# Earlier start of the first FFN gate/up chunks: the attention-to-FFN hand-over is reordered on the tensor, scalar, vector and GpSimd engines

A Trainium2 kernel in raw Bass, reviewed for correctness before it was run.

## The reference

~~~python
import numpy as np
import jax
import jax.numpy as jnp
def _softmax(x, axis=-1):
    return jax.nn.softmax(x, axis=axis)
def _gelu(x):
    return jax.nn.gelu(x, approximate=True)
def _silu(x):
    return jax.nn.silu(x)
def _sigmoid(x):
    return jax.nn.sigmoid(x)
def _layernorm(x, axis=-1, eps=1e-05):
    m = jnp.mean(x, axis=axis, keepdims=True)
    v = jnp.var(x, axis=axis, keepdims=True)
    return (x - m) / jnp.sqrt(v + eps)
def _scatter_add(tgt, idx, src, axis=0):
    return tgt.at[idx].add(src)
def _segment_sum(src, seg, n):
    return jax.ops.segment_sum(src, seg, n)
kernel_name = 'mk_seq_postln_d1_jaxref_r8_68060a'
def setup_inputs(seed: int=0):
    np.random.seed(seed)
    _w = jnp.asarray
    def _L0_attn_setup():
        import math
        import jax, jax.numpy as jnp
        import numpy as np
        D, DK, DV = (128, 128, 128)
        B, S = (4, 256)
        key = jax.random.key(seed)
        ks = jax.random.split(key, 4)
        std_qk = math.sqrt(2.0 / (D + DK))
        std_v = math.sqrt(2.0 / (D + DV))
        return {'X': jax.random.normal(ks[0], (B, S, D), dtype=jnp.float32), 'W_q': jax.random.normal(ks[1], (D, DK), dtype=jnp.float32) * std_qk, 'W_k': jax.random.normal(ks[2], (D, DK), dtype=jnp.float32) * std_qk, 'W_v': jax.random.normal(ks[3], (D, DV), dtype=jnp.float32) * std_v, 'b_q': jnp.zeros((DK,), dtype=jnp.float32), 'b_k': jnp.zeros((DK,), dtype=jnp.float32), 'b_v': jnp.zeros((DV,), dtype=jnp.float32)}
    _L0_attn_in = _L0_attn_setup()
    def _L0_ffn_setup():
        import jax, jax.numpy as jnp
        import numpy as np
        D_IN, D_HID = (128, 512)
        def _ternary(key, shape):
            return jax.random.randint(key, shape, -1, 2).astype(jnp.float32)
        def _tlin(x, w, s):
            return jnp.einsum('bsi,oi->bso', x, w) * s
        key = jax.random.key(seed)
        ks = jax.random.split(key, 12)
        inv = lambda fan: 1.0 / np.sqrt(fan).astype(np.float32)
        return {'x': jax.random.normal(ks[0], (4, 256, D_IN), dtype=jnp.float32), 'w1_w': _ternary(ks[1], (D_HID, D_IN)), 'w1_s': jax.random.uniform(ks[2], (D_HID,), dtype=jnp.float32) * inv(D_IN), 'w2_w': _ternary(ks[3], (D_HID, D_IN)), 'w2_s': jax.random.uniform(ks[4], (D_HID,), dtype=jnp.float32) * inv(D_IN), 'h1_w': _ternary(ks[5], (D_HID, D_HID)), 'h1_s': jax.random.uniform(ks[6], (D_HID,), dtype=jnp.float32) * inv(D_HID), 'h2_w': _ternary(ks[7], (D_HID, D_HID)), 'h2_s': jax.random.uniform(ks[8], (D_HID,), dtype=jnp.float32) * inv(D_HID), 'w3_w': _ternary(ks[9], (D_IN, D_HID)), 'w3_s': jax.random.uniform(ks[10], (D_IN,), dtype=jnp.float32) * inv(D_HID)}
    _L0_ffn_in = _L0_ffn_setup()
    _d = {'L0_attn_X': _L0_attn_in['X'], 'L0_attn_W_q': _L0_attn_in['W_q'], 'L0_attn_W_k': _L0_attn_in['W_k'], 'L0_attn_W_v': _L0_attn_in['W_v'], 'L0_attn_b_q': _L0_attn_in['b_q'], 'L0_attn_b_k': _L0_attn_in['b_k'], 'L0_attn_b_v': _L0_attn_in['b_v'], 'L0_ffn_w1_w': _L0_ffn_in['w1_w'], 'L0_ffn_w1_s': _L0_ffn_in['w1_s'], 'L0_ffn_w2_w': _L0_ffn_in['w2_w'], 'L0_ffn_w2_s': _L0_ffn_in['w2_s'], 'L0_ffn_h1_w': _L0_ffn_in['h1_w'], 'L0_ffn_h1_s': _L0_ffn_in['h1_s'], 'L0_ffn_h2_w': _L0_ffn_in['h2_w'], 'L0_ffn_h2_s': _L0_ffn_in['h2_s'], 'L0_ffn_w3_w': _L0_ffn_in['w3_w'], 'L0_ffn_w3_s': _L0_ffn_in['w3_s']}
    _x0 = _d['L0_attn_X']
    _d['L0_attn_X'] = jax.random.normal(jax.random.fold_in(jax.random.key(seed), 1), (2, 1024, 128), dtype=_x0.dtype)
    del _x0
    return _d
def reference(L0_attn_X, L0_attn_W_q, L0_attn_W_k, L0_attn_W_v, L0_attn_b_q, L0_attn_b_k, L0_attn_b_v, L0_ffn_w1_w, L0_ffn_w1_s, L0_ffn_w2_w, L0_ffn_w2_s, L0_ffn_h1_w, L0_ffn_h1_s, L0_ffn_h2_w, L0_ffn_h2_s, L0_ffn_w3_w, L0_ffn_w3_s):
    def _L0_attn_ref(X, W_q, W_k, W_v, b_q, b_k, b_v):
        import math
        import jax, jax.numpy as jnp
        import numpy as np
        D, DK, DV = (128, 128, 128)
        B, S = (4, 256)
        scale = 1.0 / math.sqrt(DK)
        Q = X @ W_q + b_q
        K = X @ W_k + b_k
        V = X @ W_v + b_v
        A = jnp.einsum('bsd,btd->bst', Q, K) * scale
        A = jax.nn.softmax(A, axis=2)
        return jnp.einsum('bst,btv->bsv', A, V)
    def _L0_ffn_ref(x, w1_w, w1_s, w2_w, w2_s, h1_w, h1_s, h2_w, h2_s, w3_w, w3_s):
        import jax, jax.numpy as jnp
        import numpy as np
        D_IN, D_HID = (128, 512)
        def _ternary(key, shape):
            return jax.random.randint(key, shape, -1, 2).astype(jnp.float32)
        def _tlin(x, w, s):
            return jnp.einsum('bsi,oi->bso', x, w) * s
        h = jax.nn.silu(_tlin(x, w1_w, w1_s)) * _tlin(x, w2_w, w2_s)
        h = jax.nn.gelu(_tlin(h, h1_w, h1_s), approximate=False)
        h = jax.nn.gelu(_tlin(h, h2_w, h2_s), approximate=False)
        return _tlin(h, w3_w, w3_s)
    x = L0_attn_X
    x = _layernorm(x + _L0_attn_ref(x, L0_attn_W_q, L0_attn_W_k, L0_attn_W_v, L0_attn_b_q, L0_attn_b_k, L0_attn_b_v), axis=-1)
    x = _layernorm(x + _L0_ffn_ref(x, L0_ffn_w1_w, L0_ffn_w1_s, L0_ffn_w2_w, L0_ffn_w2_s, L0_ffn_h1_w, L0_ffn_h1_s, L0_ffn_h2_w, L0_ffn_h2_s, L0_ffn_w3_w, L0_ffn_w3_s), axis=-1)
    return x
_drawn_inputs = setup_inputs
def setup_inputs(seed=0):
    import zlib
    import numpy as np
    out = dict(_drawn_inputs(seed))
    spreads = {'L0_attn_b_q': (0.0, 0.8), 'L0_attn_b_k': (0.0, 0.8), 'L0_attn_b_v': (0.0, 0.1)}
    factors = {'L0_ffn_w1_w': 8.0,
     'L0_ffn_w1_s': 8.0,
     'L0_ffn_w2_w': 8.0,
     'L0_ffn_w2_s': 8.0,
     'L0_ffn_h1_w': 8.0,
     'L0_ffn_h1_s': 8.0,
     'L0_ffn_h2_w': 8.0,
     'L0_ffn_h2_s': 8.0,
     'L0_ffn_w3_w': 8.0,
     'L0_ffn_w3_s': 8.0}
    for name, (base, spread) in spreads.items():
        noise = np.random.default_rng([zlib.crc32(name.encode()), seed]).standard_normal(out[name].shape)
        drawn = base * np.exp(spread * noise) if base else spread * noise
        out[name] = jnp.asarray(drawn.astype(out[name].dtype))
    for name, factor in factors.items():
        out[name] = (out[name] * factor).astype(out[name].dtype)
    return out
~~~

## The kernel before

This version passed the check below.

~~~python
from contextlib import ExitStack
import concourse.bass as bass
from concourse import mybir
F32 = mybir.dt.float32
F32R = mybir.dt.float32r
ALU = mybir.AluOpType
ACT = mybir.ActivationFunctionType
AX = mybir.AxisListType
P = 128
B, S, D = 2, 1024, 128
HID = 512
TILE = 512
NT = B * S // TILE
STEPS = B * S // P
PAIRS = STEPS // 2
KB = S // P
HC = HID // P
SCALE = D ** -0.5
EPS = 1e-5
W1, W2, W3, H1, H2 = 0, 1, 2, 3, 3 + HC
WCH = H2 + HC
RAW_SLOTS = 4
BUFS = 2
BQ, BK, S1, S2, HS1, HS2, S3 = 0, 1, 2, 2 + HC, 2 + 2 * HC, 2 + 3 * HC, 2 + 4 * HC
VECS = S3 + 1
def build(nc, xT, x, wqkv, bv, vecs, wffn, eye, out):
    with ExitStack() as ctx:
        def sb(name, shape, dt):
            return ctx.enter_context(nc.sbuf_tensor(name, shape, dt))
        def ps(name, shape):
            return ctx.enter_context(nc.psum_tensor(name, shape, F32))
        def sem(name):
            return ctx.enter_context(nc.semaphore(name))
        arena_a = sb("arena_a", [P, 16384], F32R)
        arena_b = sb("arena_b", [P, 5888], F32R)
        arena_c = sb("arena_c", [P, 6144], F32)
        pt_r = arena_a[:, 0:4096].rearrange("p (a k q) -> p a k q", a=2, k=KB)
        pt_l = arena_a[:, 4096:8192].rearrange("p (a k q) -> p a k q", a=2, k=KB)
        k_r = arena_a[:, 8192:10240]
        k_l = arena_a[:, 10240:12288]
        v_r = arena_a[:, 12288:14336].rearrange("p (n d) -> p n d", d=D)
        v_l = arena_a[:, 14336:16384].rearrange("p (n d) -> p n d", d=D)
        h1_r = arena_a[:, 0:2048].rearrange("p (c n) -> p c n", c=HC)
        h1_l = arena_a[:, 2048:4096].rearrange("p (c n) -> p c n", c=HC)
        h2_r = arena_a[:, 4096:6144].rearrange("p (c n) -> p c n", c=HC)
        h2_l = arena_a[:, 6144:8192].rearrange("p (c n) -> p c n", c=HC)
        xt_r = arena_b[:, 0:2048]
        xt_l = arena_b[:, 2048:4096]
        q_r = arena_b[:, 4096:4608].rearrange("p (a q) -> p a q", a=2)
        q_l = arena_b[:, 4608:5120].rearrange("p (a q) -> p a q", a=2)
        w_r = arena_b[:, 5120:5504].rearrange("p (w d) -> p w d", w=3)
        w_l = arena_b[:, 5504:5888].rearrange("p (w d) -> p w d", w=3)
        xt32 = arena_c[:, 0:2048]
        q32 = arena_c[:, 2048:4096]
        probs = arena_c[:, 4096:6144].rearrange("p (a k) -> p a k", a=2)
        tanh_g = arena_c[:, 0:1024].rearrange("p (a n) -> p a n", a=BUFS)
        u32 = arena_c[:, 1024:2048].rearrange("p (a n) -> p a n", a=BUFS)
        h0_32 = arena_c[:, 2048:3072].rearrange("p (a n) -> p a n", a=BUFS)
        yT = arena_c[:, 3072:3584]
        z = arena_c[:, 3584:4096].rearrange("p (j d) -> p j d", d=D)
        h32 = arena_c[:, 4096:6144].rearrange("p (a n) -> p a n", a=2 * BUFS)
        h0_r = sb("h0_r", [P, HC, TILE], F32R)
        h0_l = sb("h0_l", [P, HC, TILE], F32R)
        xn = sb("xn", [P, STEPS, D], F32)
        oT = sb("oT", [P, 2, 256], F32)
        attn = sb("attn", [P, 2, 2, D], F32)
        raw = sb("raw", [P, RAW_SLOTS, 512], F32)
        wf_r = sb("wf_r", [P, WCH, 512], F32R)
        wf_l = sb("wf_l", [P, WCH, 512], F32R)
        w32 = sb("w32", [P, 3, D], F32)
        bvb = sb("bvb", [P, D], F32)
        vec = sb("vec", [P, VECS], F32)
        bqs = sb("bqs", [P, 1], F32)
        half_s1 = sb("half_s1", [P, HC], F32)
        half_s1s2 = sb("half_s1s2", [P, HC], F32)
        ident = sb("ident", [P, P], F32)
        negmax = sb("negmax", [P, STEPS], F32)
        rowsum = sb("rowsum", [P, STEPS], F32)
        rinv = sb("rinv", [P, STEPS], F32)
        bn6 = sb("bn6", [P, 4, 6], F32)
        mv1 = sb("mv1", [P, STEPS, 2], F32)
        rstd1 = sb("rstd1", [P, STEPS], F32)
        mv2 = sb("mv2", [P, 4, 2], F32)
        rstd2 = sb("rstd2", [P, 4], F32)
        low_abs = sb("low_abs", [P, 512], F32)
        low_sum = sb("low_sum", [P, WCH], F32)
        low_flag = sb("low_flag", [1, 1], mybir.dt.int32)
        ones = sb("ones", [P, 1], F32)
        mhalf = sb("mhalf", [P, 4], F32)
        eps = sb("eps", [P, 4], F32)
        psum = ps("psum", [P, 8 * TILE])
        bank = [psum[:, TILE * i:TILE * (i + 1)] for i in range(8)]
        score = [psum[:, 2 * TILE * i:2 * TILE * (i + 1)] for i in range(2)]
        pt_ps = [bank[4], bank[5]]
        pv_ps, misc_ps = bank[6], bank[7]
        gate_ps, up_ps = bank[0], bank[1]
        h2_ps, h1_ps = [bank[2], bank[3]], [bank[4], bank[5]]
        y_ps, yn_ps = bank[6], bank[7]
        x1T_ps = [bank[3] if p in (PAIRS - 3, PAIRS - 2) else misc_ps for p in range(PAIRS)]
        xT_in = [sem(f"xT_in{t}") for t in range(NT)]
        wqkv_in, small_in, x_in, eye_in, out_stored = (
            sem("wqkv_in"), sem("small_in"), sem("x_in"), sem("eye_in"), sem("out_stored"))
        raw_in = [sem(f"raw_in{n}") for n in range(RAW_SLOTS)]
        wqkv_r, wqkv_l, bqs_ok = sem("wqkv_r"), sem("wqkv_l"), sem("bqs_ok")
        xT_r, xT_l = sem("xT_r"), sem("xT_l")
        k_done, q_done, v_done = sem("k_done"), sem("q_done"), sem("v_done")
        kr_ok, kl_ok, q32_ok = sem("kr_ok"), sem("kl_ok"), sem("q32_ok")
        v32_ok, vr_ok, vl_ok = sem("v32_ok"), sem("vr_ok"), sem("vl_ok")
        qr_ok, ql_ok = sem("qr_ok"), sem("ql_ok")
        s_done, max_ok, exp_ok, rinv_ok = sem("s_done"), sem("max_ok"), sem("exp_ok"), sem("rinv_ok")
        pt_done, ptr_ok, ptl_ok = sem("pt_done"), sem("ptr_ok"), sem("ptl_ok")
        pv_done, oT_ok, back_done, attn_ok = sem("pv_done"), sem("oT_ok"), sem("back_done"), sem("attn_ok")
        resid_ok, bn1_ok, mv1_ok = sem("resid_ok"), sem("bn1_ok"), sem("mv1_ok")
        var1_ok, rstd1_ok, centre1_ok, x1_ok = sem("var1_ok"), sem("rstd1_ok"), sem("centre1_ok"), sem("x1_ok")
        x1T_done, x1Tr_ok, x1Tl_ok = sem("x1T_done"), sem("x1Tr_ok"), sem("x1Tl_ok")
        wfr_ok, wfl_ok, consts_ok = sem("wfr_ok"), sem("wfl_ok"), sem("consts_ok")
        low_sum_ok, low_all, low_flag_ok = sem("low_sum_ok"), sem("low_all"), sem("low_flag_ok")
        half_s_ok, gate_done, up_done = sem("half_s_ok"), sem("gate_done"), sem("up_done")
        tanh_ok, u_ok = sem("tanh_ok"), sem("u_ok")
        h0_ok, h0r_ok, h0l_dve, h0l_pool = sem("h0_ok"), sem("h0r_ok"), sem("h0l_dve"), sem("h0l_pool")
        h1_done, h1r_ok, h1f_ok, h1l_ok = sem("h1_done"), sem("h1r_ok"), sem("h1f_ok"), sem("h1l_ok")
        h2_done, h2r_ok, h2f_ok, h2l_ok = sem("h2_done"), sem("h2r_ok"), sem("h2f_ok"), sem("h2l_ok")
        y_done, yT_ok, yn_done = sem("y_done"), sem("yT_ok"), sem("yn_done")
        z_ok, bn2_ok, mv2_ok, var2_ok, rstd2_ok, out_ok = (
            sem("z_ok"), sem("bn2_ok"), sem("mv2_ok"), sem("var2_ok"), sem("rstd2_ok"), sem("out_ok"))
        block = ctx.enter_context(nc.Block())
        @block.sync
        def _(sp):
            sp.sem_inc(out_stored, 16)
            sp.dma_start(w32[:], wqkv).then_inc(wqkv_in, 16)
            for t in range(NT):
                sp.dma_start(xt32[:, TILE * t:TILE * (t + 1)], xT[:, TILE * t:TILE * (t + 1)]).then_inc(xT_in[t], 16)
                if t == 0:
                    sp.dma_start(vec[:], vecs).then_inc(small_in, 16)
                    sp.dma_start(bvb[:], bv.broadcast_to([P, D])).then_inc(small_in, 16)
            sp.dma_start(ident[:], eye).then_inc(eye_in, 16)
            sp.dma_start(xn[:], x).then_inc(x_in, 16)
            for n in range(WCH):
                if n >= RAW_SLOTS:
                    sp.wait_ge(wfl_ok, n - RAW_SLOTS + 1)
                sp.dma_start(raw[:, n % RAW_SLOTS, :], wffn[:, n, :]).then_inc(raw_in[n % RAW_SLOTS], 16)
            with sp.Fori(0, NT) as t:
                sp.wait_ge(out_ok, t + 1)
                sp.dma_start(out[:, bass.ts(t, 4), :], z).then_inc(out_stored, 16)
            sp.wait_ge(out_stored, 16 * NT + 16)
        @block.tensor
        def _(pe):
            pe.sem_inc(h2_done, 1)
            pe.sem_inc(y_done, 1)
            pe.sem_inc(yn_done, 1)
            def split_product(dst, lhs, rhs, first, last):
                (ar, al), (br, bl) = lhs, rhs
                nc.tensor.matmul(dst, ar, br, start=first, stop=False)
                nc.tensor.matmul(dst, ar, bl, start=False, stop=False)
                return nc.tensor.matmul(dst, al, br, start=False, stop=last)
            def wcol(w):
                return w_r[:, w, :], w_l[:, w, :]
            pe.wait_ge(wqkv_l, 1)
            for t in range(NT):
                cols = slice(TILE * t, TILE * (t + 1))
                pe.wait_ge(xT_l, t + 1)
                split_product(bank[t], wcol(1), (xt_r[:, cols], xt_l[:, cols]), True, True).then_inc(k_done, 1)
                split_product(bank[4 + t], wcol(0), (xt_r[:, cols], xt_l[:, cols]), True, True).then_inc(q_done, 1)
            def scores(s):
                p, b = s // 2, s // 2 % 2
                q = slice(P * (s % 2), P * (s % 2) + P)
                pe.wait_ge(ql_ok, p + 1)
                if s == 0:
                    pe.wait_ge(kl_ok, 2)
                if s == 1:
                    pe.wait_ge(kl_ok, 4)
                if s >= 2:
                    pe.wait_ge(exp_ok, s - 1)
                for h in range(S // TILE):
                    keys = slice(S * b + TILE * h, S * b + TILE * (h + 1))
                    last = split_product(score[s % 2][:, TILE * h:TILE * (h + 1)],
                                         (q_r[:, p % 2, q], q_l[:, p % 2, q]),
                                         (k_r[:, keys], k_l[:, keys]), True, True)
                last.then_inc(s_done, 1)
            def turn_probs(s):
                pe.wait_ge(exp_ok, s + 1)
                for h in range(2):
                    if s == 0:
                        pe.wait_ge(v32_ok, h + 1)
                    else:
                        pe.wait_ge(ptl_ok, 2 * s - 1 + h)
                    for k in range(4):
                        last = nc.tensor.transpose(pt_ps[h][:, P * k:P * (k + 1)],
                                                   probs[:, s % 2, P * (4 * h + k):P * (4 * h + k + 1)], ident[:])
                    last.then_inc(pt_done, 1)
            def weigh_values(p, h):
                b = p % 2
                pe.wait_ge(ptl_ok, 4 * p + 3 + h)
                if h == 0:
                    if p < 2:
                        pe.wait_ge(vl_ok, 2 * p + 2)
                    if p == 0:
                        pe.wait_ge(v32_ok, 3)
                    else:
                        pe.wait_ge(oT_ok, p)
                for k in range(4 * h, 4 * h + 4):
                    last = split_product(pv_ps[:, 0:256], (v_r[:, KB * b + k, :], v_l[:, KB * b + k, :]),
                                         (pt_r[:, p % 2, k, :], pt_l[:, p % 2, k, :]), k == 0, k == KB - 1)
                if h == 1:
                    last.then_inc(pv_done, 1)
            def turn_back(p):
                pe.wait_ge(oT_ok, p + 1)
                if p == 0:
                    pe.wait_ge(v32_ok, 4)
                if p >= 2:
                    pe.wait_ge(x1Tl_ok, p - 1 if p < PAIRS - 1 else p - 2)
                if p:
                    pe.wait_ge(attn_ok, p)
                for u in range(2):
                    last = nc.tensor.transpose(misc_ps[:, D * u:D * (u + 1)], oT[:, p % 2, P * u:P * (u + 1)], ident[:])
                last.then_inc(back_done, 1)
            def turn_x1(p):
                pe.wait_ge(x1_ok, p + 1)
                if x1T_ps[p] is misc_ps:
                    pe.wait_ge(attn_ok, min(p + 2, PAIRS))
                if p and p != PAIRS - 3:
                    pe.wait_ge(x1Tl_ok, p)
                for u in range(2):
                    last = nc.tensor.transpose(x1T_ps[p][:, P * u:P * (u + 1)], xn[:, 2 * p + u, :], ident[:])
                last.then_inc(x1T_done, 1)
            scores(0)
            scores(1)
            for t in range(NT):
                pe.wait_ge(q32_ok, t + 1)
                for n in range(4):
                    blk = slice(TILE * t + P * n, TILE * t + P * (n + 1))
                    last = split_product(bank[4 + t][:, D * n:D * (n + 1)], (xt_r[:, blk], xt_l[:, blk]), wcol(2), True, True)
                last.then_inc(v_done, 1)
            pe.wait_ge(eye_in, 16)
            def attention_step(s):
                if s < STEPS:
                    turn_probs(s)
                if s + 2 < STEPS:
                    scores(s + 2)
                if s >= 4 and s % 2 == 0:
                    turn_back((s - 4) // 2)
                if s >= 2:
                    weigh_values((s - 2) // 2, s % 2)
                if s >= 7 and s % 2 == 1:
                    turn_x1((s - 7) // 2)
            for s in range(STEPS - 3):
                attention_step(s)
            pe.wait_ge(exp_ok, STEPS - 2)
            pe.wait_ge(low_sum_ok, WCH)
            pe.wait_ge(consts_ok, 3)
            nc.tensor.matmul(bank[2][0:1, 0:WCH], ones[:], low_sum[:], start=True, stop=True).then_inc(low_all, 1)
            turn_probs(STEPS - 3)
            pe.wait_ge(low_flag_ok, 1)
            scores(STEPS - 1)
            weigh_values(PAIRS - 3, 1)
            turn_x1(PAIRS - 5)
            has_low = pe.value_load(low_flag[0:1, 0:1], min_val=0, max_val=2**31 - 1)
            def rest(low):
                def ffn_product(dst, lhs, rhs, first, last):
                    (ar, al), (br, bl) = lhs, rhs
                    nc.tensor.matmul(dst, ar, br, start=first, stop=False)
                    if low:
                        nc.tensor.matmul(dst, al, br, start=False, stop=False)
                    return nc.tensor.matmul(dst, ar, bl, start=False, stop=last)
                def gated(t, c):
                    feats = slice(P * c, P * (c + 1))
                    cols = bass.ts(t, TILE)
                    pe.wait_ge(u_ok, HC * t + c + BUFS)
                    ffn_product(gate_ps, (wf_r[:, W1, feats], wf_l[:, W1, feats]),
                                (xt_r[:, cols], xt_l[:, cols]), True, True).then_inc(gate_done, 1)
                    pe.wait_ge(h0_ok, HC * t + c + 1)
                    ffn_product(up_ps, (wf_r[:, W2, feats], wf_l[:, W2, feats]),
                                (xt_r[:, cols], xt_l[:, cols]), True, True).then_inc(up_done, 1)
                def hidden1(t, c):
                    pe.wait_ge(h1f_ok, HC * t + c + 1)
                    for k in range(HC):
                        if c == 0:
                            pe.wait_ge(h0l_dve if k % 2 else h0l_pool, 2 * t + k // 2 + 2)
                        last = ffn_product(h1_ps[c % 2], (wf_r[:, H1 + k, P * c:P * (c + 1)], wf_l[:, H1 + k, P * c:P * (c + 1)]),
                                           (h0_r[:, k, :], h0_l[:, k, :]), k == 0, k == HC - 1)
                    last.then_inc(h1_done, 1)
                def hidden2(t, c):
                    pe.wait_ge(h2f_ok, HC * t + c + 1)
                    for k in range(HC):
                        if c == 0:
                            pe.wait_ge(h1l_ok, HC * t + k + 1 + BUFS)
                        last = ffn_product(h2_ps[c % 2], (wf_r[:, H2 + k, P * c:P * (c + 1)], wf_l[:, H2 + k, P * c:P * (c + 1)]),
                                           (h1_r[:, k, :], h1_l[:, k, :]), k == 0, k == HC - 1)
                    last.then_inc(h2_done, 1)
                def project(t):
                    pe.wait_ge(yT_ok, t + 1)
                    for k in range(HC):
                        pe.wait_ge(h2l_ok, HC * t + k + 1 + BUFS)
                        last = ffn_product(y_ps, (wf_r[:, W3, P * k:P * (k + 1)], wf_l[:, W3, P * k:P * (k + 1)]),
                                           (h2_r[:, k, :], h2_l[:, k, :]), k == 0, k == HC - 1)
                    last.then_inc(y_done, 1)
                def turn_y(t):
                    pe.wait_ge(yT_ok, t + 2)
                    pe.wait_ge(z_ok, t + 1)
                    for j in range(4):
                        last = nc.tensor.transpose(yn_ps[:, D * j:D * (j + 1)], yT[:, P * j:P * (j + 1)], ident[:])
                    last.then_inc(yn_done, 1)
                pe.wait_ge(x1Tl_ok, 2)
                turn_probs(STEPS - 2)
                turn_back(PAIRS - 3)
                gated(0, 0)
                weigh_values(PAIRS - 2, 0)
                turn_probs(STEPS - 1)
                gated(0, 1)
                weigh_values(PAIRS - 2, 1)
                turn_x1(PAIRS - 4)
                gated(0, 2)
                turn_back(PAIRS - 2)
                weigh_values(PAIRS - 1, 0)
                gated(0, 3)
                weigh_values(PAIRS - 1, 1)
                turn_x1(PAIRS - 3)
                hidden1(0, 0)
                turn_back(PAIRS - 1)
                hidden1(0, 1)
                turn_x1(PAIRS - 2)
                def tile(t, first=False, last=False):
                    if not last:
                        gated(t + 1, 0)
                    hidden1(t, 2)
                    if not last:
                        gated(t + 1, 1)
                    hidden1(t, 3)
                    if not last:
                        gated(t + 1, 2)
                    if first:
                        turn_x1(PAIRS - 1)
                    hidden2(t, 0)
                    if first:
                        pe.wait_ge(x1Tl_ok, PAIRS - 1)
                    hidden2(t, 1)
                    if not last:
                        gated(t + 1, 3)
                    hidden2(t, 2)
                    hidden2(t, 3)
                    if not last:
                        hidden1(t + 1, 0)
                    project(t)
                    if not last:
                        hidden1(t + 1, 1)
                    if first:
                        pe.wait_ge(x1Tl_ok, PAIRS)
                    turn_y(t)
                tile(0, first=True)
                with pe.Fori(1, NT - 1) as t:
                    tile(t)
                tile(NT - 1, last=True)
            with pe.If(has_low != 0):
                rest(True)
            with pe.Else():
                rest(False)
        @block.scalar
        def _(act):
            for s in (h1f_ok, h2f_ok):
                act.sem_inc(s, BUFS)
            act.sem_inc(yT_ok, 1)
            for t in range(NT):
                act.wait_ge(xT_in[t], 16)
                nc.scalar.copy(xt_r[:, TILE * t:TILE * (t + 1)], xt32[:, TILE * t:TILE * (t + 1)]).then_inc(xT_r, 1)
            act.wait_ge(small_in, 32)
            act.wait_ge(bqs_ok, 1)
            for t in range(NT):
                cols = slice(TILE * t, TILE * (t + 1))
                act.wait_ge(k_done, t + 1)
                nc.scalar.activation(k_r[:, cols], bank[t], ACT.Identity, bias=vec[:, BK:BK + 1]).then_inc(kr_ok, 1)
                act.wait_ge(q_done, t + 1)
                nc.scalar.activation(q32[:, cols], bank[4 + t], ACT.Identity, bias=bqs[:], scale=SCALE).then_inc(q32_ok, 1)
            def soften(s):
                act.wait_ge(max_ok, s + 1)
                if s >= 2:
                    act.wait_ge(pt_done, 2 * s - 2)
                nc.scalar.activation(probs[:, s % 2, :], score[s % 2], ACT.Exp, bias=negmax[:, s:s + 1],
                                     accum_out=rowsum[:, s:s + 1]).then_inc(exp_ok, 1)
            def round_v(t):
                act.wait_ge(v32_ok, t + 1)
                nc.scalar.copy(v_r[:, 4 * t:4 * t + 4, :], xt32[:, TILE * t:TILE * (t + 1)].rearrange("p (n d) -> p n d", d=D)).then_inc(vr_ok, 1)
            def round_probs(s, h):
                p = s // 2
                act.wait_ge(pt_done, 2 * s + h + 1)
                if p >= 2:
                    act.wait_ge(pv_done, p - 1)
                nc.scalar.copy(pt_r[:, p % 2, 4 * h:4 * h + 4, P * (s % 2):P * (s % 2) + P],
                               pt_ps[h].rearrange("p (k q) -> p k q", q=P)).then_inc(ptr_ok, 1)
            def sum_low(n):
                act.wait_ge(wfl_ok, n + 1)
                if n:
                    act.wait_ge(low_sum_ok, n)
                nc.scalar.activation(low_abs[:], wf_l[:, n, :].bitcast(F32), ACT.Abs, scale=2.0 ** 64,
                                     accum_out=low_sum[:, n:n + 1]).then_inc(low_sum_ok, 1)
            def take_oT(p):
                act.wait_ge(pv_done, p + 1)
                if p >= 2:
                    act.wait_ge(back_done, p - 1)
                nc.scalar.copy(oT[:, p % 2, :], pv_ps[:, 0:256]).then_inc(oT_ok, 1)
            def divide(p):
                act.wait_ge(back_done, p + 1)
                act.wait_ge(rinv_ok, p + 1)
                if p >= 2:
                    act.wait_ge(resid_ok, p - 1)
                for u in range(2):
                    last = nc.scalar.activation(attn[:, p % 2, u, :], misc_ps[:, D * u:D * (u + 1)], ACT.Identity,
                                                scale=rinv[:, 2 * p + u:2 * p + u + 1])
                last.then_inc(attn_ok, 1)
            def round_x1(p):
                act.wait_ge(x1T_done, p + 1)
                nc.scalar.copy(xt_r[:, 256 * p:256 * (p + 1)], x1T_ps[p][:, 0:256]).then_inc(x1Tr_ok, 1)
            def tanh_gate(t, c):
                act.wait_ge(gate_done, HC * t + c + 1)
                act.wait_ge(u_ok, HC * t + c + 1)
                nc.scalar.activation(tanh_g[:, c % 2, :], gate_ps, ACT.Tanh, scale=half_s1[:, c:c + 1]).then_inc(tanh_ok, 1)
            def round_h0(t, c):
                act.wait_ge(h0_ok, HC * t + c + 2)
                nc.scalar.copy(h0_r[:, c, :], h0_32[:, c % 2, :]).then_inc(h0r_ok, 1)
            soften(0)
            round_v(0)
            round_v(1)
            for s in range(STEPS + 2):
                if s >= 4 and s % 2 == 0:
                    take_oT((s - 4) // 2)
                if s >= 5 and s % 2 == 1:
                    divide((s - 5) // 2)
                if s >= 8 and s % 2 == 0:
                    round_x1((s - 8) // 2)
                if s < STEPS:
                    round_probs(s, 0)
                    round_probs(s, 1)
                if s + 1 < STEPS:
                    soften(s + 1)
                if s == 0:
                    round_v(2)
                    round_v(3)
                if 2 <= s < 2 + WCH:
                    sum_low(s - 2)
                if s == STEPS - 2:
                    act.wait_ge(half_s_ok, 2)
                    tanh_gate(0, 0)
                if s == STEPS - 1:
                    tanh_gate(0, 1)
                    round_h0(0, 0)
                if s == STEPS:
                    tanh_gate(0, 2)
                    round_h0(0, 1)
                    tanh_gate(0, 3)
                    round_h0(0, 2)
            round_h0(0, 3)
            take_oT(PAIRS - 1)
            round_x1(PAIRS - 3)
            def gelu(t, c, psum, done, value, scale, dst_r, r_ok, f_ok, l_ok, slot):
                act.wait_ge(done, value)
                nc.scalar.activation(dst_r[:, c, :], psum[c % 2], ACT.Gelu, scale=vec[:, scale + c:scale + c + 1]).then_inc(r_ok, 1)
                act.wait_ge(l_ok, HC * t + c + 1)
                nc.scalar.activation(h32[:, slot + c % 2, :], psum[c % 2], ACT.Gelu, scale=vec[:, scale + c:scale + c + 1]).then_inc(f_ok, 1)
            def gelu1(t, c):
                if c == 0:
                    act.wait_ge(h2_done, HC * t + 1)
                gelu(t, c, h1_ps, h1_done, HC * t + c + 1, HS1, h1_r, h1r_ok, h1f_ok, h1l_ok, 0)
            def gelu2(t, c):
                if c == 0:
                    act.wait_ge(y_done, t + 1)
                gelu(t, c, h2_ps, h2_done, HC * t + c + 2, HS2, h2_r, h2r_ok, h2f_ok, h2l_ok, 2)
            def take_y(t):
                act.wait_ge(y_done, t + 2)
                act.wait_ge(yn_done, t + 1)
                nc.scalar.activation(yT, y_ps, ACT.Identity, scale=vec[:, S3:S3 + 1]).then_inc(yT_ok, 1)
            nc.scalar.preload_act_table(ACT.Gelu)
            gelu1(0, 0)
            divide(PAIRS - 1)
            gelu1(0, 1)
            round_x1(PAIRS - 2)
            def tile(t, first=False, last=False):
                if not last:
                    tanh_gate(t + 1, 0)
                gelu1(t, 2)
                if not last:
                    tanh_gate(t + 1, 1)
                gelu1(t, 3)
                if not last:
                    tanh_gate(t + 1, 2)
                    round_h0(t + 1, 0)
                    round_h0(t + 1, 1)
                if first:
                    round_x1(PAIRS - 1)
                gelu2(t, 0)
                gelu2(t, 1)
                if not last:
                    round_h0(t + 1, 2)
                    tanh_gate(t + 1, 3)
                gelu2(t, 2)
                if not last:
                    round_h0(t + 1, 3)
                gelu2(t, 3)
                if not last:
                    gelu1(t + 1, 0)
                take_y(t)
                if not last:
                    gelu1(t + 1, 1)
            tile(0, first=True)
            with act.Fori(1, NT - 1) as t:
                tile(t)
            tile(NT - 1, last=True)
        @block.vector
        def _(dve):
            for s in (u_ok, h1l_ok, h2l_ok):
                dve.sem_inc(s, BUFS)
            for s in (h0_ok, h0l_dve, z_ok):
                dve.sem_inc(s, 1)
            dve.wait_ge(wqkv_in, 16)
            nc.vector.tensor_copy(w_r, w32[:]).then_inc(wqkv_r, 1)
            dve.wait_ge(wqkv_r, 1)
            nc.vector.tensor_tensor(w_l, w32[:], w_r.bitcast(F32), ALU.subtract).then_inc(wqkv_l, 1)
            def split_xT(t):
                cols = slice(TILE * t, TILE * (t + 1))
                dve.wait_ge(xT_r, t + 1)
                nc.vector.tensor_tensor(xt_l[:, cols], xt32[:, cols], xt_r[:, cols].bitcast(F32), ALU.subtract).then_inc(xT_l, 1)
            def split_k(t):
                cols = slice(TILE * t, TILE * (t + 1))
                dve.wait_ge(kr_ok, t + 1)
                nc.vector.scalar_tensor_tensor(out=k_l[:, cols], in0=bank[t], scalar=vec[:, BK:BK + 1],
                                               in1=k_r[:, cols].bitcast(F32), op0=ALU.add, op1=ALU.subtract).then_inc(kl_ok, 1)
            split_xT(0)
            dve.wait_ge(small_in, 32)
            nc.vector.tensor_scalar(bqs[:], vec[:, BQ:BQ + 1], SCALE, None, ALU.mult).then_inc(bqs_ok, 1)
            for t in range(1, NT):
                split_xT(t)
            for t in range(NT):
                split_k(t)
            nc.vector.tensor_scalar(half_s1[:], vec[:, S1:S1 + HC], 0.5, None, ALU.mult).then_inc(half_s_ok, 1)
            dve.wait_ge(half_s_ok, 1)
            nc.vector.tensor_tensor(half_s1s2[:], half_s1[:], vec[:, S2:S2 + HC], ALU.mult).then_inc(half_s_ok, 1)
            def row_max(s):
                dve.wait_ge(s_done, s + 1)
                nc.vector.tensor_reduce(negmax[:, s:s + 1], score[s % 2], AX.X, ALU.max, negate=True).then_inc(max_ok, 1)
            def bias_v(t):
                dve.wait_ge(v_done, t + 1)
                dst = xt32[:, TILE * t:TILE * (t + 1)].rearrange("p (n d) -> p n d", d=D)
                src = bank[4 + t].rearrange("p (n d) -> p n d", d=D)
                nc.vector.tensor_tensor(dst, src, bvb[:].unsqueeze(1).broadcast_to([P, 4, D]), ALU.add).then_inc(v32_ok, 1)
            def split_probs(s, h):
                p = s // 2
                dve.wait_ge(ptr_ok, 2 * s + h + 1)
                q = slice(P * (s % 2), P * (s % 2) + P)
                nc.vector.tensor_tensor(pt_l[:, p % 2, 4 * h:4 * h + 4, q], pt_ps[h].rearrange("p (k q) -> p k q", q=P),
                                        pt_r[:, p % 2, 4 * h:4 * h + 4, q].bitcast(F32), ALU.subtract).then_inc(ptl_ok, 1)
            def invert_sums(p):
                dve.wait_ge(exp_ok, 2 * p + 2)
                nc.vector.reciprocal(rinv[:, 2 * p:2 * p + 2], rowsum[:, 2 * p:2 * p + 2]).then_inc(rinv_ok, 1)
            def stats1(p):
                dve.wait_ge(resid_ok, p + 1)
                for u in range(2):
                    nc.vector.bn_stats(bn6[:, u, :], xn[:, 2 * p + u, :]).then_inc(bn1_ok, 1)
                for u in range(2):
                    dve.wait_ge(bn1_ok, 2 * p + u + 1)
                    last = nc.vector.bn_aggr(mv1[:, 2 * p + u, :], bn6[:, u, :])
                last.then_inc(mv1_ok, 1)
            def normalise1(p):
                dve.wait_ge(rstd1_ok, p + 1)
                for s in (2 * p, 2 * p + 1):
                    last = nc.vector.tensor_scalar(xn[:, s, :], xn[:, s, :], mv1[:, s, 0:1], rstd1[:, s:s + 1], ALU.subtract, ALU.mult)
                last.then_inc(x1_ok, 1)
            def split_x1(p):
                dve.wait_ge(x1Tr_ok, p + 1)
                nc.vector.tensor_tensor(xt_l[:, 256 * p:256 * (p + 1)], x1T_ps[p][:, 0:256],
                                        xt_r[:, 256 * p:256 * (p + 1)].bitcast(F32), ALU.subtract).then_inc(x1Tl_ok, 1)
            def round_weights(n):
                dve.wait_ge(raw_in[n % RAW_SLOTS], 16 * (n // RAW_SLOTS + 1))
                nc.vector.tensor_copy(wf_r[:, n, :], raw[:, n % RAW_SLOTS, :]).then_inc(wfr_ok, 1)
            def gate_u(t, c):
                dve.wait_ge(tanh_ok, HC * t + c + 1)
                nc.vector.scalar_tensor_tensor(out=u32[:, c % 2, :], in0=tanh_g[:, c % 2, :], scalar=1.0,
                                               in1=gate_ps, op0=ALU.add, op1=ALU.mult).then_inc(u_ok, 1)
            def gate_h0(t, c):
                dve.wait_ge(u_ok, HC * t + c + 1 + BUFS)
                dve.wait_ge(up_done, HC * t + c + 1)
                dve.wait_ge(h0l_dve if c % 2 else h0l_pool, 2 * t + c // 2 + 1)
                nc.vector.scalar_tensor_tensor(out=h0_32[:, c % 2, :], in0=up_ps, scalar=half_s1s2[:, c:c + 1],
                                               in1=u32[:, c % 2, :], op0=ALU.mult, op1=ALU.mult).then_inc(h0_ok, 1)
            def gate(t, c):
                gate_u(t, c)
                gate_h0(t, c)
            def split_h0(t, c):
                dve.wait_ge(h0r_ok, HC * t + c + 1)
                nc.vector.tensor_tensor(h0_l[:, c, :], h0_32[:, c % 2, :], h0_r[:, c, :].bitcast(F32), ALU.subtract).then_inc(h0l_dve, 1)
            row_max(0)
            bias_v(0)
            bias_v(1)
            row_max(1)
            bias_v(2)
            bias_v(3)
            for s in range(STEPS + 2):
                if s >= 8 and s % 2 == 0:
                    split_x1((s - 8) // 2)
                if s == STEPS - 3:
                    dve.wait_ge(low_all, 1)
                    nc.vector.tensor_reduce(low_flag[:].bitcast(F32), bank[2][0:1, 0:WCH], AX.X, ALU.add).then_inc(low_flag_ok, 1)
                if s < STEPS:
                    split_probs(s, 0)
                    split_probs(s, 1)
                if s + 2 < STEPS:
                    row_max(s + 2)
                if s % 2 == 1 and s < STEPS:
                    invert_sums(s // 2)
                if s >= 6 and s % 2 == 0 and s < STEPS:
                    stats1((s - 6) // 2)
                if s < WCH:
                    round_weights(s)
                if s == STEPS - 2:
                    dve.wait_ge(half_s_ok, 2)
                    gate(0, 0)
                if s == STEPS - 1:
                    gate(0, 1)
                if s == STEPS:
                    gate(0, 2)
                    split_h0(0, 1)
                    stats1(PAIRS - 3)
                    gate(0, 3)
                if s == STEPS + 1:
                    split_h0(0, 3)
                    stats1(PAIRS - 2)
            split_x1(PAIRS - 3)
            normalise1(PAIRS - 2)
            def split_h(t, c, f_ok, slot, dst_r, dst_l, l_ok):
                dve.wait_ge(f_ok, HC * t + c + 1 + BUFS)
                nc.vector.tensor_tensor(dst_l[:, c, :], h32[:, slot + c % 2, :], dst_r[:, c, :].bitcast(F32), ALU.subtract).then_inc(l_ok, 1)
            def split_h1(t, c):
                split_h(t, c, h1f_ok, 0, h1_r, h1_l, h1l_ok)
            def split_h2(t, c):
                split_h(t, c, h2f_ok, 2, h2_r, h2_l, h2l_ok)
            def add_residual2(t):
                dve.wait_ge(yn_done, t + 2)
                dve.wait_ge(out_stored, 16 * t + 16)
                nc.vector.tensor_tensor(z, yn_ps.rearrange("p (j d) -> p j d", d=D),
                                        xn[:, bass.ts(t, 4), :], ALU.add).then_inc(z_ok, 1)
            def stats2(t):
                dve.wait_ge(z_ok, t + 2)
                for j in range(4):
                    last = nc.vector.bn_stats(bn6[:, j, :], z[:, j, :])
                dve.drain()
                for j in range(4):
                    last = nc.vector.bn_aggr(mv2[:, j, :], bn6[:, j, :])
                last.then_inc(mv2_ok, 1)
            def normalise2(t):
                dve.wait_ge(rstd2_ok, t + 1)
                for j in range(4):
                    last = nc.vector.tensor_scalar(z[:, j, :], z[:, j, :], mv2[:, j, 0:1], rstd2[:, j:j + 1], ALU.subtract, ALU.mult)
                last.then_inc(out_ok, 1)
            split_h1(0, 0)
            stats1(PAIRS - 1)
            def tile(t, first=False, last=False):
                if not first:
                    add_residual2(t - 1)
                split_h1(t, 1)
                if not last:
                    gate(t + 1, 0)
                if first:
                    normalise1(PAIRS - 1)
                    split_x1(PAIRS - 2)
                else:
                    stats2(t - 1)
                split_h1(t, 2)
                if not last:
                    gate(t + 1, 1)
                split_h1(t, 3)
                if not last:
                    gate_u(t + 1, 2)
                if not first:
                    normalise2(t - 1)
                if not last:
                    split_h0(t + 1, 1)
                    gate_h0(t + 1, 2)
                if first:
                    split_x1(PAIRS - 1)
                split_h2(t, 0)
                split_h2(t, 1)
                if not last:
                    gate(t + 1, 3)
                split_h2(t, 2)
                if not last:
                    split_h0(t + 1, 3)
                split_h2(t, 3)
                if not last:
                    split_h1(t + 1, 0)
            tile(0, first=True)
            with dve.Fori(1, NT - 1) as t:
                tile(t)
            tile(NT - 1, last=True)
            add_residual2(NT - 1)
            stats2(NT - 1)
            normalise2(NT - 1)
        @block.gpsimd
        def _(pool):
            pool.sem_inc(h0l_pool, 1)
            nc.gpsimd.memset(mhalf[:], -0.5).then_inc(consts_ok, 1)
            nc.gpsimd.memset(eps[:], EPS).then_inc(consts_ok, 1)
            nc.gpsimd.memset(ones[:], 1.0).then_inc(consts_ok, 1)
            def split_q(p):
                i, b = p // 2, p % 2
                src = q32[:, S * b + 256 * i:S * b + 256 * (i + 1)]
                if p < 4:
                    pool.wait_ge(q32_ok, 2 * b + i // 2 + 1)
                if p >= 2:
                    pool.wait_ge(s_done, 2 * p - 2)
                nc.gpsimd.tensor_copy(q_r[:, p % 2, :], src).then_inc(qr_ok, 1)
                pool.wait_ge(qr_ok, p + 1)
                nc.gpsimd.tensor_tensor(q_l[:, p % 2, :], src, q_r[:, p % 2, :].bitcast(F32), ALU.subtract).then_inc(ql_ok, 1)
            def split_v(t):
                pool.wait_ge(vr_ok, t + 1)
                src = xt32[:, TILE * t:TILE * (t + 1)].rearrange("p (n d) -> p n d", d=D)
                nc.gpsimd.tensor_tensor(v_l[:, 4 * t:4 * t + 4, :], src, v_r[:, 4 * t:4 * t + 4, :].bitcast(F32), ALU.subtract).then_inc(vl_ok, 1)
            def add_residual(p):
                pool.wait_ge(attn_ok, p + 1)
                if p == 0:
                    pool.wait_ge(x_in, 16)
                nc.gpsimd.tensor_tensor(xn[:, 2 * p:2 * p + 2, :], attn[:, p % 2, :, :], xn[:, 2 * p:2 * p + 2, :], ALU.add).then_inc(resid_ok, 1)
            def normalise1(p):
                two = slice(2 * p, 2 * p + 2)
                pool.wait_ge(mv1_ok, p + 1)
                nc.gpsimd.tensor_scalar(rstd1[:, two], mv1[:, two, 1], EPS, None, ALU.add).then_inc(var1_ok, 1)
                pool.wait_ge(var1_ok, p + 1)
                pool.wait_ge(consts_ok, 3)
                nc.gpsimd.tensor_tensor(rstd1[:, two], rstd1[:, two], mhalf[:, 0:2], ALU.pow).then_inc(rstd1_ok, 1)
                if p < PAIRS - 2:
                    nc.gpsimd.tensor_tensor(xn[:, two, :], xn[:, two, :], mv1[:, two, 0:1].broadcast_to([P, 2, D]), ALU.subtract).then_inc(centre1_ok, 1)
                    pool.wait_ge(rstd1_ok, p + 1)
                    pool.wait_ge(centre1_ok, p + 1)
                    nc.gpsimd.tensor_tensor(xn[:, two, :], xn[:, two, :], rstd1[:, two].unsqueeze(2).broadcast_to([P, 2, D]), ALU.mult).then_inc(x1_ok, 1)
            def split_weights(n):
                pool.wait_ge(wfr_ok, n + 1)
                nc.gpsimd.tensor_tensor(wf_l[:, n, :], raw[:, n % RAW_SLOTS, :], wf_r[:, n, :].bitcast(F32), ALU.subtract).then_inc(wfl_ok, 1)
            def split_h0(t, c):
                pool.wait_ge(h0r_ok, HC * t + c + 1)
                nc.gpsimd.tensor_tensor(h0_l[:, c, :], h0_32[:, c % 2, :], h0_r[:, c, :].bitcast(F32), ALU.subtract).then_inc(h0l_pool, 1)
            split_q(0)
            split_q(1)
            for t in range(NT):
                split_v(t)
            for s in range(STEPS + 2):
                if s % 2 == 0 and s // 2 + 2 < PAIRS:
                    split_q(s // 2 + 2)
                if s >= 5 and s % 2 == 1:
                    add_residual((s - 5) // 2)
                if s >= 6 and s % 2 == 0:
                    normalise1((s - 6) // 2)
                if s < WCH:
                    split_weights(s)
                if s == STEPS - 1:
                    split_h0(0, 0)
            split_h0(0, 2)
            normalise1(PAIRS - 2)
            add_residual(PAIRS - 1)
            normalise1(PAIRS - 1)
            def invert_std2(t):
                pool.wait_ge(mv2_ok, t + 1)
                nc.gpsimd.tensor_tensor(rstd2[:], mv2[:, :, 1], eps[:], ALU.add).then_inc(var2_ok, 1)
                pool.wait_ge(var2_ok, t + 1)
                nc.gpsimd.tensor_tensor(rstd2[:], rstd2[:], mhalf[:], ALU.pow).then_inc(rstd2_ok, 1)
            def tile(t, first=False):
                if not first:
                    invert_std2(t - 1)
                split_h0(t + 1, 0)
                split_h0(t + 1, 2)
            tile(0, first=True)
            with pool.Fori(1, NT - 1) as t:
                tile(t)
            for t in (NT - 2, NT - 1):
                invert_std2(t)
def kernel(L0_attn_X, L0_attn_W_q, L0_attn_W_k, L0_attn_W_v, L0_attn_b_q, L0_attn_b_k, L0_attn_b_v,
           L0_ffn_w1_w, L0_ffn_w1_s, L0_ffn_w2_w, L0_ffn_w2_s, L0_ffn_h1_w, L0_ffn_h1_s,
           L0_ffn_h2_w, L0_ffn_h2_s, L0_ffn_w3_w, L0_ffn_w3_s):
    import numpy as np
    import concourse.bacc as bacc
    from concourse.bass_utils import run_bass_kernel_spmd
    def chunked(w):
        wt = np.asarray(w).T
        return wt.reshape(-1, P, wt.shape[1]).transpose(1, 0, 2)
    def column(v):
        return np.asarray(v).reshape(-1, P).T
    x = np.ascontiguousarray(L0_attn_X)
    arrays = {
        "x": np.ascontiguousarray(x.reshape(B, NT, 2, P, D).transpose(3, 1, 0, 2, 4)).reshape(P, STEPS, D),
        "xT": np.ascontiguousarray(x.reshape(B * S, D).T),
        "wqkv": np.ascontiguousarray(np.stack([L0_attn_W_q, L0_attn_W_k, L0_attn_W_v], axis=1)),
        "bv": np.ascontiguousarray(L0_attn_b_v).reshape(1, D),
        "vecs": np.ascontiguousarray(np.concatenate([column(v) for v in (
            L0_attn_b_q, L0_attn_b_k, L0_ffn_w1_s, L0_ffn_w2_s, L0_ffn_h1_s, L0_ffn_h2_s, L0_ffn_w3_s)], axis=1)),
        "wffn": np.ascontiguousarray(np.concatenate(
            [chunked(L0_ffn_w1_w), chunked(L0_ffn_w2_w), chunked(L0_ffn_w3_w).reshape(P, 1, HID),
             chunked(L0_ffn_h1_w), chunked(L0_ffn_h2_w)], axis=1)),
        "eye": np.eye(P, dtype=np.float32),
    }
    nc = bacc.Bacc("TRN2", target_bir_lowering=False, num_devices=1)
    args = [nc.dram_tensor(n, arrays[n].shape, mybir.dt.from_np(arrays[n].dtype), kind="ExternalInput").ap()
            for n in ("xT", "x", "wqkv", "bv", "vecs", "wffn", "eye")]
    args.append(nc.dram_tensor("out", (P, STEPS, D), F32, kind="ExternalOutput").ap())
    build(nc, *args)
    r = run_bass_kernel_spmd(nc, [arrays], core_ids=[0])
    by_step = r.results[0]["out"].reshape(P, NT, B, 2, D)
    return np.ascontiguousarray(by_step.transpose(2, 1, 3, 0, 4)).reshape(B, S, D)
~~~

## The change

The change overlaps the tail of attention with the first tile's gated FFN layer more tightly. On the tensor engine, the last score block, the remaining pair-5 value product and a pair-3 transpose move into the `has_low` branches. The four `gated(0, c)` chunks are then spread between them, each about one attention step earlier than before. The scalar, vector and GpSimd streams run their tanh, gate, rounding and split work one step earlier to match, so that `hidden1(0, 0)` can start directly after the last `weigh_values`.

~~~diff
--- before.py
+++ after.py
@@ -250,11 +250,8 @@
             pe.wait_ge(consts_ok, 3)
             nc.tensor.matmul(bank[2][0:1, 0:WCH], ones[:], low_sum[:], start=True, stop=True).then_inc(low_all, 1)
             turn_probs(STEPS - 3)
             pe.wait_ge(low_flag_ok, 1)
-            scores(STEPS - 1)
-            weigh_values(PAIRS - 3, 1)
-            turn_x1(PAIRS - 5)
             has_low = pe.value_load(low_flag[0:1, 0:1], min_val=0, max_val=2**31 - 1)
             def rest(low):
                 def ffn_product(dst, lhs, rhs, first, last):
                     (ar, al), (br, bl) = lhs, rhs
@@ -300,23 +297,26 @@
                     for j in range(4):
                         last = nc.tensor.transpose(yn_ps[:, D * j:D * (j + 1)], yT[:, P * j:P * (j + 1)], ident[:])
                     last.then_inc(yn_done, 1)
                 pe.wait_ge(x1Tl_ok, 2)
+                scores(STEPS - 1)
+                gated(0, 0)
+                weigh_values(PAIRS - 3, 1)
+                turn_x1(PAIRS - 5)
                 turn_probs(STEPS - 2)
                 turn_back(PAIRS - 3)
-                gated(0, 0)
+                gated(0, 1)
                 weigh_values(PAIRS - 2, 0)
                 turn_probs(STEPS - 1)
-                gated(0, 1)
+                gated(0, 2)
                 weigh_values(PAIRS - 2, 1)
                 turn_x1(PAIRS - 4)
-                gated(0, 2)
+                gated(0, 3)
                 turn_back(PAIRS - 2)
                 weigh_values(PAIRS - 1, 0)
-                gated(0, 3)
                 weigh_values(PAIRS - 1, 1)
+                hidden1(0, 0)
                 turn_x1(PAIRS - 3)
-                hidden1(0, 0)
                 turn_back(PAIRS - 1)
                 hidden1(0, 1)
                 turn_x1(PAIRS - 2)
                 def tile(t, first=False, last=False):
@@ -435,19 +435,14 @@
                     round_v(2)
                     round_v(3)
                 if 2 <= s < 2 + WCH:
                     sum_low(s - 2)
-                if s == STEPS - 2:
+                if s == STEPS - 3:
                     act.wait_ge(half_s_ok, 2)
                     tanh_gate(0, 0)
-                if s == STEPS - 1:
-                    tanh_gate(0, 1)
-                    round_h0(0, 0)
-                if s == STEPS:
-                    tanh_gate(0, 2)
-                    round_h0(0, 1)
-                    tanh_gate(0, 3)
-                    round_h0(0, 2)
+                if STEPS - 2 <= s <= STEPS:
+                    tanh_gate(0, s - (STEPS - 3))
+                    round_h0(0, s - (STEPS - 2))
             round_h0(0, 3)
             take_oT(PAIRS - 1)
             round_x1(PAIRS - 3)
             def gelu(t, c, psum, done, value, scale, dst_r, r_ok, f_ok, l_ok, slot):
@@ -607,18 +602,19 @@
                 if s >= 6 and s % 2 == 0 and s < STEPS:
                     stats1((s - 6) // 2)
                 if s < WCH:
                     round_weights(s)
-                if s == STEPS - 2:
+                if s == STEPS - 3:
                     dve.wait_ge(half_s_ok, 2)
                     gate(0, 0)
+                if s == STEPS - 2:
+                    gate(0, 1)
                 if s == STEPS - 1:
-                    gate(0, 1)
-                if s == STEPS:
                     gate(0, 2)
                     split_h0(0, 1)
+                if s == STEPS:
+                    gate(0, 3)
                     stats1(PAIRS - 3)
-                    gate(0, 3)
                 if s == STEPS + 1:
                     split_h0(0, 3)
                     stats1(PAIRS - 2)
             split_x1(PAIRS - 3)
@@ -746,11 +742,12 @@
                 if s >= 6 and s % 2 == 0:
                     normalise1((s - 6) // 2)
                 if s < WCH:
                     split_weights(s)
-                if s == STEPS - 1:
+                if s == STEPS - 2:
                     split_h0(0, 0)
-            split_h0(0, 2)
+                if s == STEPS:
+                    split_h0(0, 2)
             normalise1(PAIRS - 2)
             add_residual(PAIRS - 1)
             normalise1(PAIRS - 1)
             def invert_std2(t):
~~~

## The check

The check is the build for the chip, then a run in the instruction-level simulator with its race detector on. The run must end, and the outputs must be finite and agree with the reference within bounds. The ways it can end:

A. it passes
B. a data race: two accesses to the same memory (SBUF, PSUM or DRAM) that nothing orders, a PSUM bank conflict among them
C. a semaphore race: a wait that different increments can meet, or an increment or clear that is not ordered with a wait and can change what the wait sees
D. deadlock or hang: instructions wait on each other for ever, whether the build finds the cycle, the simulator stops, or the run times out
E. NaN or inf turns up in an output or on the way
F. wrong values: finite, but they differ from the reference by more than the check allows
G. a read of memory that was never written or still holds another tile's data, or an access out of bounds
H. the build refuses the kernel: no space, an operand or instruction that the hardware rules do not allow, or a check of the builder such as low-precision accumulation
I. the chip stops the program with an error

## The review, before the run

**PSUM banks 0 and 1 (least trusted).** `score[0]` is banks 0–1, and `gate_ps, up_ps = bank[0], bank[1]` reuse them. The last attention user is step 14. `scores(14)` is issued in `attention_step(12)`. DVE reads it in `row_max(14)` at its s=12. ACT reads all 1024 columns in `soften(14)` at its s=13.

The old order ran `turn_probs(STEPS - 2)` before `gated(0, 0)`. Its `pe.wait_ge(exp_ok, s + 1)` demanded `exp_ok` >= 15, so exp(14) had finished before bank 0 was rewritten.

In the new order `gated(0, 0)` directly follows `scores(STEPS - 1)`. The PE waits before it include:
- `turn_probs(13)`: `exp_ok` >= 14, `ptl_ok` >= 25 and 26.
- `low_flag_ok` >= 1, which follows DVE's `row_max(14)` but nothing of exp(14).
- `low_sum_ok` >= 11, whose last increment is ACT's s=12, before exp(14).
- `x1Tl_ok` >= 2, from DVE s=10.
- `scores(15)`: `ql_ok` >= 8, and `exp_ok` >= s-1 = 14. That covers exp(13) in banks 2–3 only.
- `gated(0, 0)` itself: `u_ok` >= 0+0+2, already met by `dve.sem_inc(s, BUFS)`; then `h0_ok` >= 1, met by the initial increment.

None of these implies `exp_ok` >= 15. `soften(14)` also cannot start early: ACT first runs `round_probs(13, 0)` and `round_probs(13, 1)`, which need `pt_done` 27 and 28 from `turn_probs(13)`. After that transpose PE has only the flag load, the branch and six score matmuls before it writes bank 0. ACT has two 512-column copies and a 1024-column exp.

The two streams therefore run side by side, and the start=True matmul may land while exp(14) reads. The Trainium skill's "PSUM — Partial Sum Buffer" page says such a same-bank, same-quadrant overlap is an error that the hardware does not arbitrate. If the write came first, the softmax of step 14 would also be wrong.

**Later gated chunks.** `gated(0, 1)` waits `u_ok` >= 3 and `h0_ok` >= 2, so its banks are drained. Chunks 2 and 3 follow the same pattern. Safe.

**Banks 2–3.** `scores(15)` waits for exp(13). It follows `low_flag_ok`, so the flag sum in bank 2 has been read. `turn_x1(5)` into bank 3 comes after `turn_probs(15)`, which waits `exp_ok` >= 16. Safe.

**Banks 4–5.** `hidden1(0, 0)` follows `weigh_values(7, 1)`, which waits `ptl_ok` >= 32. Both transposed halves have been consumed. Safe.

**Banks 6–7.** `turn_x1(3)` waits `attn_ok` >= 5 and `x1Tl_ok` >= 3. `turn_back(5)` waits `x1Tl_ok` >= 4, and `turn_back(7)` waits `x1Tl_ok` >= 5. Safe.

**Deadlock.** At ACT s=13, `tanh_gate(0, 0)` needs `gate_done` 1, which PE gives without needing ACT past that point. DVE s=13 runs `row_max(15)` after `scores(15)`, then `gate(0, 0)`. At s=14, `soften(15)` precedes `tanh_gate(0, 1)`, so `turn_probs(15)` can proceed. At s=15, `gate(0, 2)` needs `h0l_pool` >= 2, from Pool's `split_h0(0, 0)` at s=14. At s=16, `gate(0, 3)` needs `h0l_dve` >= 2, from `split_h0(0, 1)` at s=15. Pool's `split_h0(0, 2)` follows `normalise1(5)`, which needs only `stats1(5)`. No cycle.

**Semaphore totals.** Each moved operation still runs once. The `Fori` trips keep their thresholds.

**SBUF aliases.** `tanh_g` and `u32` over `xt32` are written after `gate_done`, and PE has already passed `vl_ok` >= 4. `h0_32` over `q32` follows `ql_ok` >= 8. `h1_r` over `pt_r` follows `hidden1(0, 0)`, issued after the last value product. Safe.

**Reads and numerics.** `gated(0, *)` reads `xt_r[:, 0:512]`, covered by `x1Tl_ok` >= 2. Formulas, shapes, dtypes and operand rules are unchanged.

Chances: A 6%, B 87%, C 1%, D 2%, E 0.5%, F 2.5%, G 0.5%, H 0.3%, I 0.2%.

Forecast: B.

## The result

The version failed with a data race.

~~~text
PsumBankConflict: PSUM bank conflict (core 0): PE WRITE(psum) and the earlier Activation READ(psum) both use PSUM bank 0, partitions 0-31, and nothing orders them: the earlier instruction is Activation instruction #88 and engine PE is only synchronized with Activation instructions through #83. Two engines may not access one 2048-byte PSUM bank within the same 32-partition quadrant at the same time, reads included and whether or not their bytes overlap (here partitions 0-127 on Activation and 0-127 on PE): the bank is one single-ported RAM per partition and the hardware does not arbitrate. On trn2 the NEFF runs to completion and NRT reports TRAINIUM_NC_ERROR_TYPE_PSUM_COLLISION (NRT_EXEC_COMPLETED_WITH_ERR, code 1004), a colliding read can return corrupted data and a colliding Activation or DVE write is mostly dropped; measured for every pairing of a PE write, an Activation read or write and a DVE read or write in one block, clean across quadrants and across banks. Order the two with a semaphore wait, or put them on different banks. (neuron-cc's scheduler fences such pairs, in a pass concourse does not run; Tile serializes the accesses to each PSUM bank.)
Prior Instruction I-2150 : ACT Activation wait:S[pt_done]>=26 out=[dt.float32@arena_c_set+4096:[[6144, 128], [1, 1024]], dt.float32@rowsum_set+14:[[16, 128], [1, 1]]] in=[dt.float32@psum_set:[[4096, 128], [1, 1024]], dt.float32@negmax_set+14:[[16, 128], [1, 1]], 1, 0] func=ActivationFunctionType.Exp  update:S[exp_ok]++1
Current Instruction I-1367 :  PE Matmult wait:S[u_ok]>=2 out=[dt.float32@psum_set:[[4096, 128], [1, 512]]] in=[dt.float32r@arena_b_set:[[5888, 128], [1, 512]], dt.float32r@wf_r_set:[[5632, 128], [1, 128]]] start_tensor_calc=True stop_tensor_calc=False tile_size=(128, 128) tile_position=(0, 0) 
~~~

## The repair

A later version passed the same check. Against the failing version:

~~~diff
--- before.py
+++ after.py
@@ -299,8 +299,9 @@
                     last.then_inc(yn_done, 1)
                 pe.wait_ge(x1Tl_ok, 2)
                 scores(STEPS - 1)
+                weigh_values(PAIRS - 3, 1)
+                pe.wait_ge(exp_ok, STEPS - 1)
                 gated(0, 0)
-                weigh_values(PAIRS - 3, 1)
                 turn_x1(PAIRS - 5)
                 turn_probs(STEPS - 2)
                 turn_back(PAIRS - 3)
~~~

## Why

**The two accesses.** The prior instruction is an `Exp` that reads `psum_set` columns 0–1023, which is `score[0]`, banks 0 and 1. It waits for `pt_done` >= 26 and uses `negmax_set+14` and `rowsum_set+14`. In `soften(s)` the wait is `2 * s - 2`, so this is `soften(14)`.

The current instruction is a PE matmul with `wait:S[u_ok]>=2` into columns 0–511, with `wf_r` at offset 0 and `start_tensor_calc=True`. That is the first matmul of `gated(0, 0)`, where `HC * t + c + BUFS` = 2. It writes `gate_ps`, which is `bank[0]`.

**What the change removed.** Before it, `turn_probs(STEPS - 2)` stood ahead of `gated(0, 0)`. Its `pe.wait_ge(exp_ok, s + 1)` asked for 15. Each `soften` adds one to `exp_ok` starting with `soften(0)`, so 15 means `soften(14)` has completed. That wait also guarded the reuse of banks 0–1.

After the change `gated(0, 0)` directly follows `scores(STEPS - 1)`, and `turn_probs(STEPS - 2)` comes later. No remaining PE wait reaches `soften(14)`; among them:
- `scores(15)` asks `exp_ok` >= 14, which is exp(13) in banks 2–3.
- `low_sum_ok` >= 11 reaches `sum_low(10)`.
- `u_ok` >= 2 is met by `dve.sem_inc(s, BUFS)`, and `h0_ok` >= 1 by its initial increment.

**The tool's numbers.** Count ACT compute instructions in code order:
- four `xt_r` copies, eight K and Q activations, `soften(0)` and two `round_v` make 15;
- s=0 adds 5 and ends at 20;
- s=1 ends at 23, s=2 at 27, s=3 at 31, s=4 at 36, s=5 at 42, s=6 at 47, s=7 at 53;
- s=8 to 12 add six each and end at 83.

The last instruction of s=12 is `sum_low(10)`, so #83 is the one behind `low_sum_ok` >= 11. In s=13, `divide(4)` is #84 and #85, the two `round_probs(13, h)` are #86 and #87, and `soften(14)` is #88. The message names exactly this gap: #88 against "through #83".

**The repair.** The line that cures it is `pe.wait_ge(exp_ok, STEPS - 1)` directly before `gated(0, 0)`. It asks for 15 and restores the missing edge. The same edge covers `up_ps` in bank 1, which `soften(14)` also reads and whose `h0_ok` >= 1 protects nothing on the first chunk. This is a real ordering of the read before the overwrite, not a silenced check.

The wait cannot close a cycle. `soften(14)` and the ACT work ahead of it in s=13 need `scores(14)` (through `row_max(14)`), `turn_probs(13)`, `turn_back(4)` and `weigh_values(4, 1)`, all issued earlier on PE.

Moving `weigh_values(PAIRS - 3, 1)` ahead of the wait adds no ordering with exp(14): its own wait is `ptl_ok` >= 24. By the code it gives PE work to do before the wait. The wait alone, with that line left in place, should suffice (not run).

**Not settled.** The report says that nothing orders the pair. It does not say whether the two overlapped in time in this run. It names one conflict, on bank 0, so the matching exposure of bank 1 is read from the code. The passing repair shows that no second fault remained for this check.

## On a chip

Yes, it can do harm. The PSUM page and the tool message both state that a PE write and an ACT read of one bank and quadrant at the same time are not arbitrated, end with status 1004 and can corrupt the read; by the code, a write that lands before the read would also feed gate values into the softmax of step 14. Whether the two really overlap depends on timing, and no chip run is shown.

## The review in hindsight

The review was right, in letter and in place. The deciding step was to ask what the removed order had guaranteed ("Its `pe.wait_ge(exp_ok, s + 1)` demanded `exp_ok` >= 15"), then to list the PE waits left before `gated(0, 0)` with their values and find that none implied 15. It also saw that `u_ok` >= 2 was "already met by `dve.sem_inc(s, BUFS)`", and that `low_sum_ok` >= 11 ends at ACT's s=12. The tool's "through #83" is that very point.

One small omission: for the ACT work ahead of `soften(14)` it named only the two `round_probs(13, h)` calls. `divide(4)` stands before them in s=13. This can delay the exp but not hasten it, so it does not weaken the argument. The list of later banks and the deadlock trace closed the other suspicions, and the passing repair agrees with them.

## What to carry to other kernels

When work is moved earlier on one engine, list the waits it used to stand behind, since a wait inside another helper may have been the only guard for a PSUM bank that is reused. For each bank that changes role, compute, for each engine that reads it, the exact semaphore value that means its last reader there is done, and check that some wait before the new writer reaches it. A wait that a start-up `sem_inc` already satisfies orders nothing beyond that increment on the first trip, so check which other wait orders the hand-over into a pipeline, and add one if none does.
